# Two gated cross-attention layers with quantised feed-forward and top-1 experts

A Trainium2 kernel in Tile, and a series of changes to it. Each change is traced through the code, then its result is given.

The kernel keeps the 2048 token rows in four `xg` tiles and passes them through a first cross-attention, a fake-quantised gated feed-forward, a second cross-attention with bias and mask, and a top-1 mixture of eight experts. TensorE does the products and transposes into PSUM, ScalarE and VectorE evacuate and do softmax, normalisation and quantisation, GpSimd builds the bias tiles, and the sync and scalar queues issue the loads. Each later phase opens its own pools on the bytes and banks that a closed phase gave back, while `const`, `xTp`, `xnp` and `small` stay open throughout and `akv` sits on the right side until `att.close()`. The scheduler derives every semaphore from the recorded accesses, and a tile's release depends on all its accesses. The SBUF page of the Trainium skill leaves about 208 KiB of a partition for tiles, and each tile is padded to a multiple of 32 bytes.

## The inputs

The reference program's inputs, by name, type and shape:

~~~text
x: float32 [2, 1024, 256]
ctx_1024: float32 [2, 77, 256]
mask_BxS2_bf0: bool [2, 77]
g_xattn: float32 [2]
g_ffn: float32 [2]
L0_xattn_Wq: float32 [256, 256]
L0_xattn_bq: float32 [256]
L0_xattn_Wk: float32 [256, 256]
L0_xattn_bk: float32 [256]
L0_xattn_Wv: float32 [256, 256]
L0_xattn_bv: float32 [256]
L0_ffn_w_gate: float32 [768, 256]
L0_ffn_w_up: float32 [768, 256]
L0_ffn_w_down: float32 [256, 768]
L1_xattn_Wq: float32 [256, 256]
L1_xattn_bq: float32 [256]
L1_xattn_Wk: float32 [256, 256]
L1_xattn_bk: float32 [256]
L1_xattn_Wv: float32 [256, 256]
L1_xattn_bv: float32 [256]
L1_xattn_Wo: float32 [256, 256]
L1_xattn_bo: float32 [256]
L1_xattn_logit_scale: float32 [16]
L1_xattn_bias_table: float32 [257, 16]
L1_ffn_w_red: float32 [256, 16]
L1_ffn_wg: float32 [8, 16]
L1_ffn_W1: float32 [8, 256, 512]
L1_ffn_b1: float32 [8, 512]
L1_ffn_W2: float32 [8, 512, 256]
L1_ffn_b2: float32 [8, 256]
~~~

## The kernel

This version passes the check below.

~~~python
from contextlib import ExitStack
import concourse.bass as bass
import concourse.tile as tile
from concourse import bass_isa, mybir
from concourse.masks import make_identity
from concourse._compat import with_exitstack
FP = mybir.dt.float32
BF = mybir.dt.bfloat16
U8 = mybir.dt.uint8
AF = mybir.ActivationFunctionType
ALU = mybir.AluOpType
AX = mybir.AxisListType
PSUM = bass.MemoryType.PSUM
P = 128
B, S, D = 2, 1024, 256
K = 77
NB = B * S // 512
NH, HD = 16, 16
H8 = 8
FF = 768
NF = FF // P
E, HID = 8, 512
NHC = HID // P
QMAX = 32767.0
EPS = 1e-5
FLT_MAX = 3.4028234663852886e38
MAGIC = 12582912.0
@with_exitstack
def flamingo_kernel(
    ctx: ExitStack,
    tc: tile.TileContext,
    x_in, ctx_r, mask_r, g_xattn, g_ffn,
    wq0, bq0, wk0, bk0, wv0, bv0,
    w_gate, w_up, w_down,
    wq1, bq1, wk1, bk1, wv1, bv1, wo1, bo1, logit_scale, bias_ext,
    w_red, wg, w1, b1, w2, b2,
    out,
):
    nc = tc.nc
    EXT = bias_ext.shape[1]
    const = ctx.enter_context(tc.tile_pool(name="const", bufs=1))
    xTp = ctx.enter_context(tc.tile_pool(name="xTp", bufs=NB))
    att = ctx.enter_context(ExitStack())
    akv = att.enter_context(tc.tile_pool(name="akv", bufs=1, side="right"))
    xnp = ctx.enter_context(tc.tile_pool(name="xnp", bufs=3))
    small = ctx.enter_context(tc.tile_pool(name="small", bufs=4))
    x_rows = x_in.rearrange("b (n t p) d -> (b n) p t d", t=4, p=P)
    out_rows = out.rearrange("b (n t p) d -> (b n) p t d", t=4, p=P)
    xg = []
    for g in range(NB):
        xt = const.tile([P, 4, D], FP, tag=f"x{g}", name=f"x{g}")
        xg.append(xt)
    ctxs = akv.tile([K, B, D], FP, tag="ctxs", name="ctxs")
    nc.scalar.dma_start(out=ctxs, in_=ctx_r.rearrange("b k d -> k b d"))
    nc.sync.dma_start(out=xg[0], in_=x_rows[0])
    nc.sync.dma_start(out=xg[1], in_=x_rows[1])
    def load_w(src, name):
        t = akv.tile([P, 2, D], FP, tag=name, name=name)
        nc.scalar.dma_start(out=t, in_=src.rearrange("(c p) o -> p c o", p=P))
        return t
    def load_col(src, name):
        t = akv.tile([P, 2], FP, tag=name, name=name)
        with nc.allow_non_contiguous_dma(reason="a bias of 256 elements, one per partition"):
            nc.scalar.dma_start(out=t, in_=src.rearrange("(c p) -> p c", p=P))
        return t
    def load_rows(src, n, rows, name):
        t = akv.tile([rows, n], FP, tag=name, name=name)
        nc.scalar.dma_start(out=t, in_=src.partition_broadcast(rows))
        return t
    wk0_s, wq0_s, wv0_s = load_w(wk0, "wk0"), load_w(wq0, "wq0"), load_w(wv0, "wv0")
    bk0_s, bq0_s = load_col(bk0, "bk0"), load_col(bq0, "bq0")
    bv0_s = load_rows(bv0, D, K, "bv0")
    gates = const.tile([P, 4], FP, tag="gates", name="gates")
    nc.scalar.dma_start(out=gates[:, 0:2], in_=g_xattn.partition_broadcast(P))
    nc.scalar.dma_start(out=gates[:, 2:4], in_=g_ffn.partition_broadcast(P))
    nc.sync.dma_start(out=xg[2], in_=x_rows[2])
    nc.sync.dma_start(out=xg[3], in_=x_rows[3])
    ident = const.tile([P, P], FP, tag="ident", name="ident")
    make_identity(nc, ident)
    eps_t = const.tile([P, 1], FP, tag="eps", name="eps_t")
    nc.gpsimd.memset(eps_t, EPS)
    hm = akv.tile([P, H8], FP, tag="hm", name="hm")
    nc.gpsimd.memset(hm, 1.0)
    nc.gpsimd.affine_select(out=hm, in_=hm, compare_op=ALU.is_ge, fill=0.0, base=0,
                            pattern=[[-HD, H8]], channel_multiplier=1)
    nc.gpsimd.affine_select(out=hm, in_=hm, compare_op=ALU.is_ge, fill=0.0, base=HD - 1,
                            pattern=[[HD, H8]], channel_multiplier=-1)
    em8 = const.tile([P, E], FP, tag="em8", name="em8")
    for e in range(E):
        nc.gpsimd.memset(em8[:, e : e + 1], float(e - E))
    tg = const.tile([P, 4], FP, tag="tg", name="tg")
    nc.scalar.activation(tg, gates, AF.Tanh)
    def layer_norm(b, psum, amax=None):
        st = small.tile([P, 8, 6], FP, tag="st", name="st")
        mv = small.tile([P, 8, 2], FP, tag="mv", name="mv")
        for i in range(8):
            xt = xg[2 * b + i // 4][:, i % 4, :]
            nc.vector.bn_stats(st[:, i, :], xt)
            nc.vector.bn_aggr(mv[:, i, :], st[:, i, :])
        std = small.tile([P, 8], FP, tag="std", name="std")
        nc.scalar.activation(std, mv[:, :, 1], AF.Sqrt, bias=eps_t)
        rstd = small.tile([P, 8], FP, tag="rstd", name="rstd")
        nc.vector.reciprocal(rstd, std)
        res = []
        for gg in range(2):
            xT = xTp.tile([P, 2, 512], FP, tag="xT", name="xT")
            for pr in range(2):
                tp = psum.tile([P, 2, 2, P], FP, tag="tr", name="ln_tp")
                for t in range(2):
                    i = gg * 4 + pr * 2 + t
                    xn = xnp.tile([P, D], FP, tag="xn", name="xn")
                    nc.vector.tensor_scalar(
                        xn, xg[2 * b + gg][:, pr * 2 + t, :], mv[:, i, 0:1], rstd[:, i : i + 1],
                        ALU.subtract, ALU.mult,
                    )
                    for c in range(2):
                        nc.tensor.transpose(tp[:, c, t, :], xn[:, c * P : (c + 1) * P], ident)
                nc.scalar.copy(
                    xT[:, :, pr * 256 : (pr + 1) * 256], tp.rearrange("p c t q -> p c (t q)")
                )
            if amax is not None:
                g = 2 * b + gg
                nc.vector.tensor_reduce(
                    amax[:, g : g + 1], xT, AX.XY, ALU.max, apply_absolute_value=True
                )
            res.append(xT)
        return res
    ffw = ctx.enter_context(ExitStack())
    wTp = ffw.enter_context(tc.tile_pool(name="wTp", bufs=1))
    wgT = wTp.tile([P, 2, FF], FP, tag="wgT", name="wgT")
    wuT = wTp.tile([P, 2, FF], FP, tag="wuT", name="wuT")
    wdT = wTp.tile([P, NF, D], FP, tag="wdT", name="wdT")
    with tc.tile_pool(name="a0", bufs=2) as ap, tc.tile_pool(name="wn", bufs=1, side="right") as wn, \
            tc.tile_pool(name="a0_mm", bufs=3, space=PSUM) as ps_mm, \
            tc.tile_pool(name="a0_tr", bufs=2, space=PSUM) as ps_tr, \
            tc.tile_pool(name="a0_sc", bufs=2, space=PSUM) as ps_sc:
        xT0 = [None] * NB
        xT0[0:2] = layer_norm(0, ps_tr)
        ctxT = akv.tile([P, 2, B, K], FP, tag="ctxT", name="ctxT")
        tpc = ps_tr.tile([P, 2, B, P], FP, tag="tr", name="tpc")
        for c in range(2):
            for b in range(B):
                nc.tensor.transpose(
                    tpc[:, c, b, :K], ctxs[:, b, c * P : (c + 1) * P], ident[:K, :K]
                )
        nc.vector.tensor_copy(ctxT, tpc[:, :, :, :K])
        def keys(wk, dc):
            kp = ps_mm.tile([P, 512], FP, tag="mm", name="kp")
            for c in range(2):
                nc.tensor.matmul(
                    kp[:, : B * K],
                    lhsT=wk[:, c, dc * P : (dc + 1) * P],
                    rhs=ctxT[:, c].rearrange("p b k -> p (b k)"),
                    start=(c == 0), stop=(c == 1),
                )
            return kp
        def values(wv, bv, v):
            for b in range(B):
                vp = ps_mm.tile([P, 512], FP, tag="mm", name="vp")
                for c in range(2):
                    nc.tensor.matmul(
                        vp[:K, :D], lhsT=ctxT[:, c, b, :], rhs=wv[:, c, :],
                        start=(c == 0), stop=(c == 1),
                    )
                nc.vector.tensor_tensor(v[:, b, :], vp[:K, :D], bv, ALU.add)
        kT0 = akv.tile([P, 2, B, K], FP, tag="kT0", name="kT0")
        for dc in range(2):
            kp = keys(wk0_s, dc)
            nc.vector.tensor_scalar(
                kT0[:, dc].rearrange("p b k -> p (b k)"), kp[:, : B * K],
                bk0_s[:, dc : dc + 1], None, ALU.add,
            )
        v0 = akv.tile([K, B, D], FP, tag="v0", name="v0")
        values(wv0_s, bv0_s, v0)
        wg_n = wn.tile([P, NF, D], FP, tag="wg_n", name="wg_n")
        nc.sync.dma_start(out=wg_n, in_=w_gate.rearrange("(i p) h -> p i h", p=P))
        wu_n = wn.tile([P, NF, D], FP, tag="wu_n", name="wu_n")
        nc.sync.dma_start(out=wu_n, in_=w_up.rearrange("(i p) h -> p i h", p=P))
        wd_n = wn.tile([P, 2, FF], FP, tag="wd_n", name="wd_n")
        nc.sync.dma_start(out=wd_n, in_=w_down.rearrange("(c p) i -> p c i", p=P))
        wk1_s, wq1_s, wv1_s, wo1_s = (
            load_w(wk1, "wk1"), load_w(wq1, "wq1"), load_w(wv1, "wv1"), load_w(wo1, "wo1"))
        bk1_s, bq1_s = load_col(bk1, "bk1"), load_col(bq1, "bq1")
        bv1_s = load_rows(bv1, D, K, "bv1")
        bo1_s = load_rows(bo1, D, P, "bo1")
        ls = akv.tile([P, 2, H8], FP, tag="ls", name="ls")
        nc.scalar.dma_start(
            out=ls.rearrange("p c h -> p (c h)"), in_=logit_scale.partition_broadcast(P))
        m_u8 = akv.tile([P, B, K], U8, tag="m_u8", name="m_u8")
        nc.scalar.dma_start(
            out=m_u8.rearrange("p b k -> p (b k)"),
            in_=mask_r.rearrange("b k -> (b k)").partition_broadcast(P))
        def attention0(b):
            for gg in range(2):
                g = 2 * b + gg
                qT = ap.tile([P, 2, 512], FP, tag="qT", name="qT")
                for dc in range(2):
                    qp = ps_mm.tile([P, 512], FP, tag="mm", name="qp")
                    for c in range(2):
                        nc.tensor.matmul(
                            qp, lhsT=wq0_s[:, c, dc * P : (dc + 1) * P], rhs=xT0[g][:, c, :],
                            start=(c == 0), stop=(c == 1),
                        )
                    nc.scalar.activation(
                        qT[:, dc, :], qp, AF.Identity, bias=bq0_s[:, dc : dc + 1])
                sp = ps_sc.tile([P, 4, P], FP, tag="sc", name="sp")
                for t in range(4):
                    for dc in range(2):
                        nc.tensor.matmul(
                            sp[:, t, :K], lhsT=qT[:, dc, t * P : (t + 1) * P], rhs=kT0[:, dc, b, :],
                            start=(dc == 0), stop=(dc == 1),
                        )
                mx = small.tile([P, 4], FP, tag="mx", name="mx")
                nc.vector.tensor_reduce(mx, sp[:, :, :K], AX.X, ALU.max)
                es = ap.tile([P, 4, K], FP, tag="es", name="es")
                nc.vector.tensor_tensor(
                    es, sp[:, :, :K], mx.unsqueeze(2).to_broadcast([P, 4, K]), ALU.subtract)
                nc.scalar.activation(es, es, AF.Exp, scale=1.0 / 16.0)
                sm = small.tile([P, 4], FP, tag="sm", name="sm")
                nc.vector.tensor_reduce(sm, es, AX.X, ALU.add)
                rs = small.tile([P, 4], FP, tag="rs", name="rs")
                nc.vector.reciprocal(rs, sm)
                nc.vector.tensor_scalar(rs, rs, tg[:, 0:1], None, ALU.mult)
                tp = ps_tr.tile([P, 4, P], FP, tag="tr", name="a0_tp")
                for t in range(4):
                    nc.tensor.transpose(tp[:K, t, :], es[:, t, :], ident)
                eT = ap.tile([K, 4, P], FP, tag="eT", name="eT")
                nc.scalar.copy(eT, tp[:K])
                for pr in range(2):
                    op = ps_mm.tile([P, 2, D], FP, tag="mm", name="op")
                    for t in range(2):
                        nc.tensor.matmul(
                            op[:, t, :], lhsT=eT[:, pr * 2 + t, :], rhs=v0[:, b, :],
                            start=True, stop=True)
                    for t in range(2):
                        i = pr * 2 + t
                        nc.vector.scalar_tensor_tensor(
                            xg[g][:, i, :], op[:, t, :], rs[:, i : i + 1], xg[g][:, i, :],
                            ALU.mult, ALU.add)
        attention0(0)
        amax_x = const.tile([P, NB], FP, tag="amax_x", name="amax_x")
        xT0[2:4] = layer_norm(1, ps_tr)
        attention0(1)
        def dequant(w, n):
            nb = n // 32
            wb = w.rearrange("p (n k) -> p n k", k=32)
            s = small.tile([P, 24], FP, tag="lp_s", name="lp_s")
            r = small.tile([P, 24], FP, tag="lp_r", name="lp_r")
            nc.vector.tensor_reduce(s[:, :nb], wb, AX.X, ALU.max, apply_absolute_value=True)
            nc.vector.tensor_scalar(s[:, :nb], s[:, :nb], 1.0 / 7.0, 1e-12, ALU.mult, ALU.max)
            nc.vector.reciprocal(r[:, :nb], s[:, :nb])
            nc.vector.tensor_tensor(wb, wb, r[:, :nb].unsqueeze(2).to_broadcast([P, nb, 32]), ALU.mult)
            nc.vector.tensor_scalar(w, w, MAGIC, MAGIC, ALU.add, ALU.subtract)
            nc.vector.tensor_tensor(wb, wb, s[:, :nb].unsqueeze(2).to_broadcast([P, nb, 32]), ALU.mult)
        for nat, wT in ((wu_n, wuT), (wg_n, wgT)):
            for i in range(NF):
                dequant(nat[:, i, :], D)
            for c in range(2):
                for i0 in (0, 4):
                    n = min(4, NF - i0)
                    tp = ps_tr.tile([P, 4, P], FP, tag="tr", name="w_tp")
                    for i in range(n):
                        nc.tensor.transpose(tp[:, i, :], nat[:, i0 + i, c * P : (c + 1) * P], ident)
                    nc.scalar.copy(
                        wT[:, c, i0 * P : (i0 + n) * P], tp[:, :n].rearrange("p i q -> p (i q)"))
        for c in range(2):
            dequant(wd_n[:, c, :], FF)
        for i0 in range(0, NF, 2):
            tp = ps_tr.tile([P, 2, 2, P], FP, tag="tr", name="wd_tp")
            for i in range(2):
                for c in range(2):
                    nc.tensor.transpose(
                        tp[:, i, c, :], wd_n[:, c, (i0 + i) * P : (i0 + i + 1) * P], ident)
            nc.scalar.copy(wdT[:, i0 : i0 + 2, :], tp.rearrange("p i c q -> p i (c q)"))
        lsm = small.tile([P, 2, H8], FP, tag="lsm", name="lsm")
        nc.vector.tensor_tensor(lsm, ls, hm.unsqueeze(1).to_broadcast([P, 2, H8]), ALU.mult)
        hs = akv.tile([P, 2], FP, tag="hs", name="hs")
        nc.vector.tensor_reduce(hs, lsm, AX.X, ALU.add)
        nc.scalar.activation(hs, hs, AF.Exp)
        nc.vector.tensor_scalar(hs, hs, 4.0, 0.25, ALU.min, ALU.mult)
        neg = akv.tile([P, B, K], FP, tag="neg", name="neg")
        keep = akv.tile([P, B, K], FP, tag="keep", name="keep")
        nc.vector.tensor_scalar(keep, m_u8, -1.0, 1.0, ALU.mult, ALU.add)
        nc.vector.tensor_scalar(neg, m_u8, -FLT_MAX, None, ALU.mult)
        kbd = akv.tile([P, 2, B, H8, K], FP, tag="kbd", name="kbd")
        for dc in range(2):
            kp = keys(wk1_s, dc)
            kh = ap.tile([P, B, K], FP, tag="kh", name="kh")
            khf = kh.rearrange("p b k -> p (b k)")
            nc.vector.tensor_scalar(
                khf, kp[:, : B * K], bk1_s[:, dc : dc + 1], hs[:, dc : dc + 1], ALU.add, ALU.mult)
            nc.vector.tensor_tensor(kh, kh, keep, ALU.mult)
            for b in range(B):
                nc.vector.tensor_tensor(
                    kbd[:, dc, b],
                    kh[:, b, :].unsqueeze(1).to_broadcast([P, H8, K]),
                    hm.unsqueeze(2).to_broadcast([P, H8, K]),
                    ALU.mult,
                )
        v1 = akv.tile([K, B, D], FP, tag="v1", name="v1")
        values(wv1_s, bv1_s, v1)
        nc.vector.tensor_scalar(bo1_s, bo1_s, tg[:, 1:2], None, ALU.mult)
        xT1 = layer_norm(0, ps_tr, amax_x) + layer_norm(1, ps_tr, amax_x)
    def act_scale(acc):
        m = small.tile([P, 1], FP, tag="q_m", name="q_m")
        nc.vector.tensor_reduce(m, acc, AX.X, ALU.max)
        am = small.tile([P, 1], FP, tag="q_am", name="q_am")
        nc.gpsimd.partition_all_reduce(am, m, P, bass_isa.ReduceOp.max)
        sc = const.tile([P, 2], FP, tag=f"q_sc{act_scale.n}", name="q_sc")
        act_scale.n += 1
        nc.vector.tensor_scalar(sc[:, 0:1], am, 1.0 / QMAX, 1e-12, ALU.mult, ALU.max)
        nc.vector.reciprocal(sc[:, 1:2], sc[:, 0:1])
        return sc
    act_scale.n = 0
    def quantize(t, sc):
        nc.scalar.activation(t, t, AF.Copy, bias=MAGIC, scale=sc[:, 1:2])
    def dequantize(t, sc):
        nc.vector.tensor_scalar(t, t, MAGIC, sc[:, 0:1], ALU.subtract, ALU.mult)
    with tc.tile_pool(name="ff", bufs=1, reuse_waits="tile") as fp, tc.tile_pool(name="fs", bufs=2, reuse_waits="tile") as fs, \
            tc.tile_pool(name="f_mm", bufs=4, reuse_waits="tile", space=PSUM) as ps_mm, \
            tc.tile_pool(name="f_tr", bufs=2, reuse_waits="tile", space=PSUM) as ps_tr:
        sx = act_scale(amax_x)
        for g in range(NB):
            quantize(xT1[g], sx)
            dequantize(xT1[g], sx)
        ups = [fp.tile([P, NB, 512], FP, tag=f"up{i}", name=f"up{i}") for i in range(NF)]
        gas = [fp.tile([P, NB, 512], FP, tag=f"ga{i}", name=f"ga{i}") for i in range(NF)]
        amax = [const.tile([P, NF], FP, tag=f"amax{j}", name=f"amax{j}") for j in range(4)]
        def abs_max(j, i, t):
            nc.vector.tensor_reduce(
                amax[j][:, i : i + 1], t, AX.XY, ALU.max, apply_absolute_value=True)
        for j, (dst, wT) in enumerate(((gas, wgT), (ups, wuT))):
            for i in range(NF):
                for g in range(NB):
                    mp = ps_mm.tile([P, 512], FP, tag="mm", name="mp")
                    for c in range(2):
                        nc.tensor.matmul(
                            mp, lhsT=wT[:, c, i * P : (i + 1) * P], rhs=xT1[g][:, c, :],
                            start=(c == 0), stop=(c == 1),
                        )
                    nc.scalar.copy(dst[i][:, g, :], mp)
                abs_max(j, i, dst[i])
            if j == 0:
                sg = act_scale(amax[0])
        su = act_scale(amax[1])
        for i in range(NF):
            ga = gas[i]
            quantize(ga, sg)
            dequantize(ga, sg)
            for hh in range(2):
                gh = ga[:, 2 * hh : 2 * hh + 2, :]
                sig = fs.tile([P, 2, 512], FP, tag="sig", name="sig")
                nc.scalar.activation(sig, gh, AF.Sigmoid)
                nc.scalar.activation(sig, sig, AF.Copy, bias=MAGIC, scale=65536.0)
                nc.vector.tensor_scalar(sig, sig, MAGIC + 65535.0, MAGIC, ALU.min, ALU.subtract)
                nc.vector.scalar_tensor_tensor(
                    gh, sig, 1.0 / 65536.0, gh, ALU.mult, ALU.mult)
            abs_max(2, i, ga)
        s2 = act_scale(amax[2])
        for i in range(NF):
            quantize(ups[i], su)
            dequantize(ups[i], su)
        for i in range(NF):
            quantize(gas[i], s2)
            dequantize(gas[i], s2)
            nc.vector.tensor_tensor(gas[i], gas[i], ups[i], ALU.mult)
            abs_max(3, i, gas[i])
        so = act_scale(amax[3])
        for i in range(NF):
            quantize(gas[i], so)
            dequantize(gas[i], so)
        for g in range(NB):
            for pr in range(2):
                dp = ps_mm.tile([P, 2, D], FP, tag="mm", name="dp")
                for t in range(2):
                    col = (pr * 2 + t) * P
                    for i in range(NF):
                        nc.tensor.matmul(
                            dp[:, t, :], lhsT=gas[i][:, g, col : col + P], rhs=wdT[:, i, :],
                            start=(i == 0), stop=(i == NF - 1),
                        )
                for t in range(2):
                    xt = xg[g][:, pr * 2 + t, :]
                    nc.vector.scalar_tensor_tensor(
                        xt, dp[:, t, :], tg[:, 2:3], xt, ALU.mult, ALU.add)
        xT2 = layer_norm(0, ps_tr) + layer_norm(1, ps_tr)
    ffw.close()
    moe = ctx.enter_context(tc.tile_pool(name="moe", bufs=1, reuse_waits="tile"))
    w1_s = moe.tile([P, E, 2, HID], FP, tag="w1", name="w1_s")
    with tc.tile_pool(name="bias", bufs=1, reuse_waits="tile") as bp, tc.tile_pool(name="a1", bufs=2, reuse_waits="tile") as ap, \
            tc.tile_pool(name="a1_sc", bufs=2, reuse_waits="tile", space=PSUM) as ps_sc, \
            tc.tile_pool(name="a1_tr", bufs=2, reuse_waits="tile", space=PSUM) as ps_tr, \
            tc.tile_pool(name="a1_mm", bufs=2, reuse_waits="tile", space=PSUM) as ps_mm:
        btiles = [[None] * 3 for _ in range(B)]
        for i in range(3):
            raw = bp.tile([P, NH, K], FP, tag="braw", name=f"braw{i}")
            nc.sync.dma_start(
                out=raw, in_=bass.AP(bias_ext.tensor, P * i, [[1, P], [EXT, NH], [1, K]]))
            for b in range(B):
                bt = bp.tile([P, NH, K], FP, tag=f"bt{b}{i}", name=f"bt{b}{i}")
                nc.gpsimd.tensor_tensor(
                    bt, raw, keep[:, b, :].unsqueeze(1).to_broadcast([P, NH, K]), ALU.mult)
                nc.gpsimd.tensor_tensor(
                    bt, bt, neg[:, b, :].unsqueeze(1).to_broadcast([P, NH, K]), ALU.add)
                btiles[b][i] = bt
        for e in range(E):
            nc.sync.dma_start(
                out=w1_s[:, e], in_=w1[e].rearrange("(c p) h -> p c h", p=P))
        w_red_s = moe.tile([P, 2, 16], FP, tag="w_red", name="w_red_s")
        nc.scalar.dma_start(out=w_red_s, in_=w_red.rearrange("(c p) g -> p c g", p=P))
        wg_s = moe.tile([E, 16], FP, tag="wg", name="wg_s")
        nc.scalar.dma_start(out=wg_s, in_=wg)
        b1_s = moe.tile([P, HID], FP, tag="b1", name="b1_s")
        nc.gpsimd.memset(b1_s, 0.0)
        nc.scalar.dma_start(out=b1_s[:E, :], in_=b1)
        b2_s = moe.tile([P, D], FP, tag="b2", name="b2_s")
        nc.gpsimd.memset(b2_s, 0.0)
        nc.scalar.dma_start(out=b2_s[:E, :], in_=b2)
        def attention1(b):
            for gg in range(2):
                g = 2 * b + gg
                qT = ap.tile([P, 2, 512], FP, tag="qT", name="qT1")
                for dc in range(2):
                    qp = ps_mm.tile([P, 512], FP, tag="mm", name="qp1")
                    for c in range(2):
                        nc.tensor.matmul(
                            qp, lhsT=wq1_s[:, c, dc * P : (dc + 1) * P], rhs=xT2[g][:, c, :],
                            start=(c == 0), stop=(c == 1),
                        )
                    nc.scalar.activation(
                        qT[:, dc, :], qp, AF.Identity, bias=bq1_s[:, dc : dc + 1])
                for pr in range(2):
                    rs = small.tile([P, 2, NH], FP, tag="rs1", name="rs1")
                    op = ps_mm.tile([P, 2, D], FP, tag="mm", name="op1")
                    for t in range(2):
                        i = pr * 2 + t
                        bt = btiles[b][min(gg * 4 + i, 2)]
                        es = ap.tile([P, NH, K], FP, tag="es", name="es1")
                        for dc in range(2):
                            sp = ps_sc.tile([P, 2, 512], FP, tag="sc", name="sp1")
                            for hh in range(2):
                                nc.tensor.matmul(
                                    sp[:, hh, : 4 * K],
                                    lhsT=qT[:, dc, i * P : (i + 1) * P],
                                    rhs=kbd[:, dc, b, 4 * hh : 4 * hh + 4, :].rearrange(
                                        "p h k -> p (h k)"),
                                    start=True, stop=True,
                                )
                            hsl = slice(dc * H8, (dc + 1) * H8)
                            nc.vector.tensor_tensor(
                                es[:, hsl, :].rearrange("p (a h) k -> p a (h k)", a=2),
                                sp[:, :, : 4 * K],
                                bt[:, hsl, :].rearrange("p (a h) k -> p a (h k)", a=2),
                                ALU.add,
                            )
                        mx = small.tile([P, NH], FP, tag="mx1", name="mx1")
                        nc.vector.tensor_reduce(mx, es, AX.X, ALU.max)
                        nc.vector.tensor_tensor(
                            es, es, mx.unsqueeze(2).to_broadcast([P, NH, K]), ALU.subtract)
                        nc.scalar.activation(es, es, AF.Exp)
                        nc.vector.tensor_reduce(rs[:, t, :], es, AX.X, ALU.add)
                        eT = ap.tile([K, NH, P], FP, tag="eT", name="eT1")
                        for q4 in range(4):
                            tp = ps_tr.tile([P, 4, P], FP, tag="tr", name="a1_tp")
                            for h in range(4):
                                nc.tensor.transpose(tp[:K, h, :], es[:, q4 * 4 + h, :], ident)
                            nc.scalar.copy(eT[:, q4 * 4 : q4 * 4 + 4, :], tp[:K])
                        for h in range(NH):
                            nc.tensor.matmul(
                                op[:, t, h * HD : (h + 1) * HD],
                                lhsT=eT[:, h, :], rhs=v1[:, b, h * HD : (h + 1) * HD],
                                start=True, stop=True,
                            )
                    nc.vector.reciprocal(rs, rs)
                    an = ap.tile([P, 2 * NH, HD], FP, tag="an", name="an")
                    nc.vector.tensor_tensor(
                        an, op.rearrange("p t (h d) -> p (t h) d", d=HD),
                        rs.rearrange("p t h -> p (t h)").unsqueeze(2).to_broadcast(
                            [P, 2 * NH, HD]),
                        ALU.mult,
                    )
                    anf = an.rearrange("p (t h) d -> p t (h d)", t=2)
                    tp = ps_tr.tile([P, 2, 2, P], FP, tag="tr", name="an_tp")
                    for t in range(2):
                        for c in range(2):
                            nc.tensor.transpose(
                                tp[:, t, c, :], anf[:, t, c * P : (c + 1) * P], ident)
                    aT = ap.tile([P, 2, 2, P], FP, tag="aT", name="aT")
                    nc.scalar.copy(aT, tp)
                    yp = ps_mm.tile([P, 2, D], FP, tag="mm", name="yp")
                    for t in range(2):
                        for c in range(2):
                            nc.tensor.matmul(
                                yp[:, t, :], lhsT=aT[:, t, c, :], rhs=wo1_s[:, c, :],
                                start=(c == 0), stop=(c == 1),
                            )
                    for t in range(2):
                        xt = xg[g][:, pr * 2 + t, :]
                        nc.gpsimd.tensor_tensor(xt, xt, bo1_s, ALU.add)
                        nc.vector.scalar_tensor_tensor(
                            xt, yp[:, t, :], tg[:, 1:2], xt, ALU.mult, ALU.add)
        attention1(0)
        attention1(1)
        xT3 = layer_norm(0, ps_tr) + layer_norm(1, ps_tr)
    att.close()
    with tc.tile_pool(name="rt", bufs=1, reuse_waits="tile", side="right") as rp, tc.tile_pool(name="ex", bufs=2, reuse_waits="tile", side="right") as xp:
        w2_s = rp.tile([P, E, NHC, D], FP, tag="w2", name="w2_s")
        for e in range(E):
            nc.sync.dma_start(
                out=w2_s[:, e], in_=w2[e].rearrange("(c p) o -> p c o", p=P))
        ohT = rp.tile([P, NB * 512], FP, tag="ohT", name="ohT")
        nc.gpsimd.memset(ohT, 0.0)
        ohb = rp.tile([P, NB * 512], BF, tag="ohb", name="ohb")
        sel = rp.tile([P, E, P], BF, tag="sel", name="sel")
        nc.vector.tensor_copy(sel, ident[:, :E].unsqueeze(2).to_broadcast([P, E, P]))
        wgT_s = rp.tile([16, E], FP, tag="wgT_s", name="wgT_s")
        fac = rp.tile([P, NB, 4], FP, tag="fac", name="fac")
        with tc.tile_pool(name="r_mm", bufs=2, reuse_waits="tile", space=PSUM) as ps_mm, \
                tc.tile_pool(name="r_l", bufs=2, reuse_waits="tile", space=PSUM) as ps_l:
            sq = small.tile([E, 16], FP, tag="wg_sq", name="wg_sq")
            nc.vector.tensor_tensor(sq, wg_s, wg_s, ALU.mult)
            nrm = small.tile([E, 1], FP, tag="wg_nrm", name="wg_nrm")
            nc.vector.tensor_reduce(nrm, sq, AX.X, ALU.add)
            nc.scalar.activation(nrm, nrm, AF.Sqrt)
            nc.vector.tensor_scalar(nrm, nrm, 1e-4, None, ALU.max)
            nc.vector.reciprocal(nrm, nrm)
            nc.vector.tensor_scalar(wg_s, wg_s, nrm, None, ALU.mult)
            wtp = ps_l.tile([16, E], FP, tag="l", name="wtp")
            nc.tensor.matmul(wtp, lhsT=wg_s, rhs=ident[:E, :E], start=True, stop=True)
            nc.vector.tensor_copy(wgT_s, wtp)
            for g in range(NB):
                rp_ = ps_mm.tile([16, 512], FP, tag="mm", name="xr")
                for c in range(2):
                    nc.tensor.matmul(
                        rp_, lhsT=w_red_s[:, c, :], rhs=xT3[g][:, c, :],
                        start=(c == 0), stop=(c == 1))
                xr = xp.tile([16, 512], FP, tag="xr", name="xr_s")
                nc.scalar.copy(xr, rp_)
                lp = ps_l.tile([P, 4, E], FP, tag="l", name="lp")
                for t in range(4):
                    nc.tensor.matmul(
                        lp[:, t, :], lhsT=xr[:, t * P : (t + 1) * P], rhs=wgT_s,
                        start=True, stop=True)
                lg = small.tile([P, 4, E], FP, tag="lg", name="lg")
                nc.vector.tensor_copy(lg, lp)
                lm = small.tile([P, 4], FP, tag="lm", name="lm")
                nc.vector.tensor_reduce(lm, lg, AX.X, ALU.max)
                lmb = lm.unsqueeze(2).to_broadcast([P, 4, E])
                ex = small.tile([P, 4, E], FP, tag="ex", name="ex")
                nc.vector.tensor_tensor(ex, lg, lmb, ALU.subtract)
                nc.scalar.activation(ex, ex, AF.Exp)
                sm = small.tile([P, 4], FP, tag="sm", name="sm3")
                nc.vector.tensor_reduce(sm, ex, AX.X, ALU.add)
                nc.vector.reciprocal(sm, sm)
                nc.vector.tensor_scalar(fac[:, g, :], sm, tg[:, 3:4], None, ALU.mult)
                em8b = em8.unsqueeze(1).to_broadcast([P, 4, E])
                eq = small.tile([P, 4, E], FP, tag="eq", name="eq")
                nc.vector.tensor_tensor(eq, lg, lmb, ALU.is_equal)
                nc.vector.tensor_tensor(eq, eq, em8b, ALU.mult)
                ix = small.tile([P, 4], FP, tag="ix", name="ix")
                nc.vector.tensor_reduce(ix, eq, AX.X, ALU.min)
                oh = small.tile([P, 4, E], FP, tag="oh", name="oh")
                nc.vector.tensor_tensor(
                    oh, em8b, ix.unsqueeze(2).to_broadcast([P, 4, E]), ALU.is_equal)
                op = ps_mm.tile([E, 4, P], FP, tag="mm", name="oh_tp")
                for t in range(4):
                    nc.tensor.matmul(
                        op[:, t, :], lhsT=oh[:, t, :], rhs=ident, start=True, stop=True)
                nc.vector.tensor_copy(
                    ohT[:E, g * 512 : (g + 1) * 512], op.rearrange("e t q -> e (t q)"))
                nc.vector.tensor_copy(
                    ohb[:, g * 512 : (g + 1) * 512], ohT[:, g * 512 : (g + 1) * 512])
        with tc.tile_pool(name="m_h", bufs=1, reuse_waits="tile", space=PSUM) as ps_h, \
                tc.tile_pool(name="m_o", bufs=1, reuse_waits="tile", space=PSUM) as ps_o, \
                tc.tile_pool(name="m_b", bufs=2, reuse_waits="tile", space=PSUM) as ps_b:
            for g in range(NB):
                cols = slice(g * 512, (g + 1) * 512)
                mk = xp.tile([P, E, 512], BF, tag="mk", name="mk")
                hp = [ps_h.tile([P, 512], FP, tag=f"h{c}", name=f"h{c}") for c in range(NHC)]
                for e in range(E):
                    mp = ps_b.tile([P, 512], FP, tag="b", name="mkp")
                    nc.tensor.matmul(
                        mp, lhsT=sel[:, e, :], rhs=ohb[:, cols], start=True, stop=True)
                    nc.scalar.copy(mk[:, e, :], mp)
                    xm = xp.tile([P, 2, 512], FP, tag="xm", name="xm")
                    nc.vector.tensor_tensor(
                        xm, xT3[g], mk[:, e, :].unsqueeze(1).to_broadcast([P, 2, 512]), ALU.mult)
                    for hc in range(NHC):
                        for c in range(2):
                            nc.tensor.matmul(
                                hp[hc], lhsT=w1_s[:, e, c, hc * P : (hc + 1) * P],
                                rhs=xm[:, c, :], start=(e == 0 and c == 0), stop=False)
                gT = xp.tile([P, NHC, 512], FP, tag="gT", name="gT")
                for hc in range(NHC):
                    nc.tensor.matmul(
                        hp[hc], lhsT=b1_s[:, hc * P : (hc + 1) * P], rhs=ohT[:, cols],
                        start=False, stop=True)
                    nc.scalar.activation(gT[:, hc, :], hp[hc], AF.Gelu)
                yp = [ps_o.tile([P, 512], FP, tag=f"o{c}", name=f"o{c}") for c in range(2)]
                for e in range(E):
                    gm = xp.tile([P, NHC, 512], FP, tag="gm", name="gm")
                    nc.vector.tensor_tensor(
                        gm, gT, mk[:, e, :].unsqueeze(1).to_broadcast([P, NHC, 512]), ALU.mult)
                    for c in range(2):
                        for hc in range(NHC):
                            nc.tensor.matmul(
                                yp[c], lhsT=w2_s[:, e, hc, c * P : (c + 1) * P],
                                rhs=gm[:, hc, :], start=(e == 0 and hc == 0), stop=False)
                yT = xp.tile([P, 2, 512], FP, tag="yT", name="yT")
                for c in range(2):
                    nc.tensor.matmul(
                        yp[c], lhsT=b2_s[:, c * P : (c + 1) * P], rhs=ohT[:, cols],
                        start=False, stop=True)
                    nc.scalar.copy(yT[:, c, :], yp[c])
                for pr in range(2):
                    tp = ps_b.tile([P, 2, D], FP, tag="b", name="y_tp")
                    for t in range(2):
                        col = (pr * 2 + t) * P
                        for c in range(2):
                            nc.tensor.transpose(
                                tp[:, t, c * P : (c + 1) * P], yT[:, c, col : col + P], ident)
                    for t in range(2):
                        i = pr * 2 + t
                        xt = xg[g][:, i, :]
                        nc.vector.scalar_tensor_tensor(
                            xt, tp[:, t, :], fac[:, g, i : i + 1], xt, ALU.mult, ALU.add)
                nc.sync.dma_start(out=out_rows[g], in_=xg[g])
_NAMES = [
    "x", "ctx", "mask", "g_xattn", "g_ffn",
    "L0_xattn_Wq", "L0_xattn_bq", "L0_xattn_Wk", "L0_xattn_bk", "L0_xattn_Wv", "L0_xattn_bv",
    "L0_ffn_w_gate", "L0_ffn_w_up", "L0_ffn_w_down",
    "L1_xattn_Wq", "L1_xattn_bq", "L1_xattn_Wk", "L1_xattn_bk", "L1_xattn_Wv", "L1_xattn_bv",
    "L1_xattn_Wo", "L1_xattn_bo", "L1_xattn_logit_scale", "bias_ext",
    "L1_ffn_w_red", "L1_ffn_wg", "L1_ffn_W1", "L1_ffn_b1", "L1_ffn_W2", "L1_ffn_b2",
]
def kernel(**inputs):
    import numpy as _np
    import concourse.bacc as _bacc
    from concourse.bass_utils import run_bass_kernel_spmd as _run
    laid = {k: _np.asarray(v) for k, v in inputs.items()}
    laid["ctx"] = laid.pop("ctx_1024")[:, ::-1, :]
    laid["mask"] = laid.pop("mask_BxS2_bf0")[:, ::-1]
    table = laid.pop("L1_xattn_bias_table")
    rows = 128 + K
    laid["bias_ext"] = _np.pad(
        table[:rows][::-1].T, ((0, 0), (0, 3 * P + K - 1 - rows)), mode="edge")
    nc = _bacc.Bacc("TRN2", target_bir_lowering=False, num_devices=1)
    arrays, args = {}, []
    for name in _NAMES:
        a = _np.ascontiguousarray(laid[name])
        arrays[f"in_{name}_dram"] = a
        args.append(nc.dram_tensor(
            f"in_{name}_dram", a.shape, mybir.dt.from_np(a.dtype), kind="ExternalInput").ap())
    args.append(nc.dram_tensor("out_0_dram", (B, S, D), FP, kind="ExternalOutput").ap())
    with tile.TileContext(nc) as tc:
        flamingo_kernel(tc, *args)
    r = _run(nc, [arrays], core_ids=[0])
    return r.results[0]["out_0_dram"]
~~~

## The check

Each version is built for the chip and then run in the instruction-level simulator with its race detector on. The run must end, and the outputs must be finite and agree with the reference within bounds. A version can fail by a data race (a PSUM bank conflict among them), a semaphore race, a deadlock, NaN or inf, wrong values, a read of memory that it has not written, or a refusal by the build. The simulator fills memory that was never written with NaN and refuses most reads of bytes that still belong to an earlier tile. Tile gives a tile its slot at its first write; tiles of one tag take their slots in the order in which the code first writes them, while other ready work may be reordered; a deadlock over slots is found when the kernel is built.

## Change 1, to the kernel above

~~~diff
--- before.py
+++ after.py
@@ -502,8 +502,7 @@
         attention1(0)
         attention1(1)
         xT3 = layer_norm(0, ps_tr) + layer_norm(1, ps_tr)
-    att.close()
-    with tc.tile_pool(name="rt", bufs=1, reuse_waits="tile", side="right") as rp, tc.tile_pool(name="ex", bufs=2, reuse_waits="tile", side="right") as xp:
+    with tc.tile_pool(name="rt", bufs=1) as rp, tc.tile_pool(name="ex", bufs=2) as xp:
         w2_s = rp.tile([P, E, NHC, D], FP, tag="w2", name="w2_s")
         for e in range(E):
             nc.sync.dma_start(
@@ -515,8 +514,8 @@
         nc.vector.tensor_copy(sel, ident[:, :E].unsqueeze(2).to_broadcast([P, E, P]))
         wgT_s = rp.tile([16, E], FP, tag="wgT_s", name="wgT_s")
         fac = rp.tile([P, NB, 4], FP, tag="fac", name="fac")
-        with tc.tile_pool(name="r_mm", bufs=2, reuse_waits="tile", space=PSUM) as ps_mm, \
-                tc.tile_pool(name="r_l", bufs=2, reuse_waits="tile", space=PSUM) as ps_l:
+        with tc.tile_pool(name="r_mm", bufs=2, space=PSUM) as ps_mm, \
+                tc.tile_pool(name="r_l", bufs=2, space=PSUM) as ps_l:
             sq = small.tile([E, 16], FP, tag="wg_sq", name="wg_sq")
             nc.vector.tensor_tensor(sq, wg_s, wg_s, ALU.mult)
             nrm = small.tile([E, 1], FP, tag="wg_nrm", name="wg_nrm")
~~~

The change removes `att.close()`, so `akv` stays open through the last phase; it moves `rt` and `ex` to the default side and drops `reuse_waits="tile"` from them and from `r_mm` and `r_l`. Two things are to be checked: whether `akv`, `moe`, `rt` and `ex` fit together in a partition, and whether first writes in the four pools wait for earlier users of their bytes.

Per partition, `const` holds 16.94 KiB, `xTp` 16, `xnp` 3, `small` 6.25 and `moe` 35.19, of which `w1_s` alone is 32. `akv`, no longer closed, holds 36.72, so 114.09 KiB is taken before the last phase opens. `rt` adds 32 KiB for `w2_s`, 8 for `ohT`, 4 for `ohb`, 2 for `sel` and 96 bytes more, which makes 160.19.

`ex` has `bufs=2` over `mk` 8, `xr` 2, `xm` 4, `gT` 8, `gm` 8 and `yT` 4 KiB: 34 doubled is 68. The sum is 228.2 KiB against about 208. The two sides share one partition, so moving a pool from one to the other gains nothing. `rt` still fits; `ex` does not.

On the waits: `rt` and `ex` would lie over bytes of `bias` and `a1`, and `r_mm` and `r_l` over banks of the `a1_*` pools. That block ends before these pools open, and each release depends on all accesses, so no order is broken there. Space is assigned at build time, so the build refuses `ex`.

Verdict: the build refuses it.

Result: the version was refused by the build.

~~~text
ValueError: Not enough space for pool "ex" with 68 kb per partition, max_allocated=0 in MemoryType.SB. There was 47.65625 kb per partition left
  Pool allocated at kernel.py:505
  line 655, in kernel: flamingo_kernel(tc, *args)
~~~

## Change 2, to the kernel above

~~~diff
--- before.py
+++ after.py
@@ -130,13 +130,13 @@
     wgT = wTp.tile([P, 2, FF], FP, tag="wgT", name="wgT")
     wuT = wTp.tile([P, 2, FF], FP, tag="wuT", name="wuT")
     wdT = wTp.tile([P, NF, D], FP, tag="wdT", name="wdT")
-    with tc.tile_pool(name="a0", bufs=2) as ap, tc.tile_pool(name="wn", bufs=1, side="right") as wn, \
+    with tc.tile_pool(name="a0", bufs=2) as ap, tc.tile_pool(name="wn", bufs=1) as wn, \
             tc.tile_pool(name="a0_mm", bufs=3, space=PSUM) as ps_mm, \
             tc.tile_pool(name="a0_tr", bufs=2, space=PSUM) as ps_tr, \
             tc.tile_pool(name="a0_sc", bufs=2, space=PSUM) as ps_sc:
         xT0 = [None] * NB
         xT0[0:2] = layer_norm(0, ps_tr)
-        ctxT = akv.tile([P, 2, B, K], FP, tag="ctxT", name="ctxT")
+        ctxT = const.tile([P, 2, B, K], FP, tag="ctxT", name="ctxT")
         tpc = ps_tr.tile([P, 2, B, P], FP, tag="tr", name="tpc")
         for c in range(2):
             for b in range(B):
@@ -163,14 +163,14 @@
                         start=(c == 0), stop=(c == 1),
                     )
                 nc.vector.tensor_tensor(v[:, b, :], vp[:K, :D], bv, ALU.add)
-        kT0 = akv.tile([P, 2, B, K], FP, tag="kT0", name="kT0")
+        kT0 = const.tile([P, 2, B, K], FP, tag="kT0", name="kT0")
         for dc in range(2):
             kp = keys(wk0_s, dc)
             nc.vector.tensor_scalar(
                 kT0[:, dc].rearrange("p b k -> p (b k)"), kp[:, : B * K],
                 bk0_s[:, dc : dc + 1], None, ALU.add,
             )
-        v0 = akv.tile([K, B, D], FP, tag="v0", name="v0")
+        v0 = const.tile([K, B, D], FP, tag="v0", name="v0")
         values(wv0_s, bv0_s, v0)
         wg_n = wn.tile([P, NF, D], FP, tag="wg_n", name="wg_n")
         nc.sync.dma_start(out=wg_n, in_=w_gate.rearrange("(i p) h -> p i h", p=P))
@@ -639,7 +639,7 @@
     from concourse.bass_utils import run_bass_kernel_spmd as _run
     laid = {k: _np.asarray(v) for k, v in inputs.items()}
     laid["ctx"] = laid.pop("ctx_1024")[:, ::-1, :]
-    laid["mask"] = laid.pop("mask_BxS2_bf0")[:, ::-1]
+    laid["mask"] = laid.pop("mask_BxS2_bf0")[:, ::-1].astype(_np.bool_, copy=False)
     table = laid.pop("L1_xattn_bias_table")
     rows = 128 + K
     laid["bias_ext"] = _np.pad(
@@ -648,6 +648,8 @@
     arrays, args = {}, []
     for name in _NAMES:
         a = _np.ascontiguousarray(laid[name])
+        if a.dtype == _np.bool_:
+            a = a.view(_np.uint8)
         arrays[f"in_{name}_dram"] = a
         args.append(nc.dram_tensor(
             f"in_{name}_dram", a.shape, mybir.dt.from_np(a.dtype), kind="ExternalInput").ap())
~~~

The change moves `wn` to the default side, puts `ctxT`, `kT0` and `v0` in `const` instead of `akv`, and passes a boolean mask as uint8. Two things are to be checked: whether `ff` and `fs` tiles placed over `wn`'s bytes wait for the last reads of `wg_n`, `wu_n` and `wd_n`, and whether the larger `const` fits beside every later pool.

`wg_n`, `wu_n` and `wd_n` are loaded on the sync queue, rewritten by `dequant`, and read last by the transposes into `w_tp` and `wd_tp`. All of that stands inside the block that opens `wn`. When it closes, `ff` starts above `wTp`, where `a0` started, and its twelve 8 KiB tiles cover the 15.69 KiB of `a0` and the 18 KiB of `wn`; `fs` lies beyond them. The first write of an `ff` tile is `nc.scalar.copy(dst[i][:, g, :], mp)`. In tile mode it waits for the release of the tiles under it, which depends on those transposes. They are all earlier lines, so the wait points backwards.

`ctxT` and `kT0` take 1,248 bytes each and `v0` 2,048, so `const` grows by 4.44 KiB to 21.38 and `akv` shrinks equally. The feed-forward phase keeps its sum of 200.91 KiB. The last phase, without `akv`, reaches 195.91. Both stay under 208, and each new tag has its own slot.

The mask arrives as uint8, the dtype of `m_u8`, with its order kept by `ascontiguousarray`.

Verdict: it passes the check.

Result: the version passed the check.

## Change 3, to the kernel above

~~~diff
--- before.py
+++ after.py
@@ -183,10 +183,10 @@
         bk1_s, bq1_s = load_col(bk1, "bk1"), load_col(bq1, "bq1")
         bv1_s = load_rows(bv1, D, K, "bv1")
         bo1_s = load_rows(bo1, D, P, "bo1")
-        ls = akv.tile([P, 2, H8], FP, tag="ls", name="ls")
+        ls = const.tile([P, 2, H8], FP, tag="ls", name="ls")
         nc.scalar.dma_start(
             out=ls.rearrange("p c h -> p (c h)"), in_=logit_scale.partition_broadcast(P))
-        m_u8 = akv.tile([P, B, K], U8, tag="m_u8", name="m_u8")
+        m_u8 = const.tile([P, B, K], U8, tag="m_u8", name="m_u8")
         nc.scalar.dma_start(
             out=m_u8.rearrange("p b k -> p (b k)"),
             in_=mask_r.rearrange("b k -> (b k)").partition_broadcast(P))
@@ -274,15 +274,15 @@
             nc.scalar.copy(wdT[:, i0 : i0 + 2, :], tp.rearrange("p i c q -> p i (c q)"))
         lsm = small.tile([P, 2, H8], FP, tag="lsm", name="lsm")
         nc.vector.tensor_tensor(lsm, ls, hm.unsqueeze(1).to_broadcast([P, 2, H8]), ALU.mult)
-        hs = akv.tile([P, 2], FP, tag="hs", name="hs")
+        hs = const.tile([P, 2], FP, tag="hs", name="hs")
         nc.vector.tensor_reduce(hs, lsm, AX.X, ALU.add)
         nc.scalar.activation(hs, hs, AF.Exp)
         nc.vector.tensor_scalar(hs, hs, 4.0, 0.25, ALU.min, ALU.mult)
-        neg = akv.tile([P, B, K], FP, tag="neg", name="neg")
-        keep = akv.tile([P, B, K], FP, tag="keep", name="keep")
+        neg = const.tile([P, B, K], FP, tag="neg", name="neg")
+        keep = const.tile([P, B, K], FP, tag="keep", name="keep")
         nc.vector.tensor_scalar(keep, m_u8, -1.0, 1.0, ALU.mult, ALU.add)
         nc.vector.tensor_scalar(neg, m_u8, -FLT_MAX, None, ALU.mult)
-        kbd = akv.tile([P, 2, B, H8, K], FP, tag="kbd", name="kbd")
+        kbd = const.tile([P, 2, B, H8, K], FP, tag="kbd", name="kbd")
         for dc in range(2):
             kp = keys(wk1_s, dc)
             kh = ap.tile([P, B, K], FP, tag="kh", name="kh")
@@ -639,7 +639,7 @@
     from concourse.bass_utils import run_bass_kernel_spmd as _run
     laid = {k: _np.asarray(v) for k, v in inputs.items()}
     laid["ctx"] = laid.pop("ctx_1024")[:, ::-1, :]
-    laid["mask"] = laid.pop("mask_BxS2_bf0")[:, ::-1]
+    laid["mask"] = laid.pop("mask_BxS2_bf0")[:, ::-1].astype(_np.bool_, copy=False)
     table = laid.pop("L1_xattn_bias_table")
     rows = 128 + K
     laid["bias_ext"] = _np.pad(
@@ -648,6 +648,8 @@
     arrays, args = {}, []
     for name in _NAMES:
         a = _np.ascontiguousarray(laid[name])
+        if a.dtype == _np.bool_:
+            a = a.view(_np.uint8)
         arrays[f"in_{name}_dram"] = a
         args.append(nc.dram_tensor(
             f"in_{name}_dram", a.shape, mybir.dt.from_np(a.dtype), kind="ExternalInput").ap())
~~~

The change moves `ls`, `m_u8`, `hs`, `neg`, `keep` and `kbd` from `akv` to `const` and passes the mask as a uint8 view of a boolean array. Two things are to be checked: whether the larger `const` fits beside `moe`, `rt` and `ex`, and whether `rt` and `ex` tiles wait for the last readers of what remains in `akv`.

The moved tiles take 64 bytes for `ls`, 160 for `m_u8`, 32 for `hs`, 640 each for `neg` and `keep`, and 9,856 for `kbd`: 11,392 bytes, or 11.13 KiB. `const` becomes 28.06 KiB. Beside `rt` and `ex` stand `const`, `xTp` 16, `xnp` 3, `small` 6.25 and `moe` 35.19; with 46.09 and 68 the sum is 202.59 KiB, under about 208. While `akv` is open the bytes only change pool, so the feed-forward phase stays at 200.91.

`akv` keeps 25.59 KiB. Its late readers are the matmuls on `wq1_s`, `v1` and `wo1_s`, the activation with `bq1_s` and the GpSimd add of `bo1_s`, all in the two `attention1` calls before `att.close()`. `rt` and `ex` are in tile mode, so a first write such as the DMA into `w2_s` waits for the releases of the tiles it covers. None of those readers needs a transfer queued behind `w2_s` on sync, so no circle forms.

The uint8 view matches `m_u8`, and its bytes are 0 or 1.

Verdict: it passes the check.

Result: the version passed the check.

## Change 4, on top of change 3

~~~diff
--- before.py
+++ after.py
@@ -183,10 +183,10 @@
         bk1_s, bq1_s = load_col(bk1, "bk1"), load_col(bq1, "bq1")
         bv1_s = load_rows(bv1, D, K, "bv1")
         bo1_s = load_rows(bo1, D, P, "bo1")
-        ls = const.tile([P, 2, H8], FP, tag="ls", name="ls")
+        ls = akv.tile([P, 2, H8], FP, tag="ls", name="ls")
         nc.scalar.dma_start(
             out=ls.rearrange("p c h -> p (c h)"), in_=logit_scale.partition_broadcast(P))
-        m_u8 = const.tile([P, B, K], U8, tag="m_u8", name="m_u8")
+        m_u8 = akv.tile([P, B, K], U8, tag="m_u8", name="m_u8")
         nc.scalar.dma_start(
             out=m_u8.rearrange("p b k -> p (b k)"),
             in_=mask_r.rearrange("b k -> (b k)").partition_broadcast(P))
@@ -297,7 +297,7 @@
                     hm.unsqueeze(2).to_broadcast([P, H8, K]),
                     ALU.mult,
                 )
-        v1 = akv.tile([K, B, D], FP, tag="v1", name="v1")
+        v1 = const.tile([K, B, D], FP, tag="v1", name="v1")
         values(wv1_s, bv1_s, v1)
         nc.vector.tensor_scalar(bo1_s, bo1_s, tg[:, 1:2], None, ALU.mult)
         xT1 = layer_norm(0, ps_tr, amax_x) + layer_norm(1, ps_tr, amax_x)
@@ -639,7 +639,7 @@
     from concourse.bass_utils import run_bass_kernel_spmd as _run
     laid = {k: _np.asarray(v) for k, v in inputs.items()}
     laid["ctx"] = laid.pop("ctx_1024")[:, ::-1, :]
-    laid["mask"] = laid.pop("mask_BxS2_bf0")[:, ::-1].astype(_np.bool_, copy=False)
+    laid["mask"] = laid.pop("mask_BxS2_bf0")[:, ::-1]
     table = laid.pop("L1_xattn_bias_table")
     rows = 128 + K
     laid["bias_ext"] = _np.pad(
@@ -648,8 +648,6 @@
     arrays, args = {}, []
     for name in _NAMES:
         a = _np.ascontiguousarray(laid[name])
-        if a.dtype == _np.bool_:
-            a = a.view(_np.uint8)
         arrays[f"in_{name}_dram"] = a
         args.append(nc.dram_tensor(
             f"in_{name}_dram", a.shape, mybir.dt.from_np(a.dtype), kind="ExternalInput").ap())
~~~

The change returns `ls` and `m_u8` to `akv`, moves `v1` to `const`, and drops the mask's boolean cast and uint8 view. Two things are to be checked: whether `v1` keeps its bytes from `values` to the last matmul of `attention1` with `const` still fitting, and whether the uncast mask's DRAM tensor has the dtype that the DMA into `m_u8` needs.

`values` writes `v1` with two VectorE adds, one per batch, and `attention1` reads it as `rhs` in 16 heads times 16 row blocks, 256 matmuls. In `const` the tag `v1` occurs once with `bufs=1`, so no later tile takes that slot, and the read-after-write edge puts the adds first. `const` now holds 12.91 KiB more than in the kernel above: `hs` 32 bytes, `neg` and `keep` 640 each, `kbd` 9,856 and `v1` 2,048. The last phase sums to 204.38 KiB, under about 208, and the feed-forward phase to 200.91.

The host lines for the mask are again letter for letter those of the kernel above, as is the scalar-queue load into `m_u8`. The DMA page of the Trainium skill says that a transfer issued from ACT cannot cast. Since the kernel above builds and computes right values, `mybir.dt.from_np(a.dtype)` gives the check's mask a dtype that this load moves uncast. In `akv`, `m_u8` is last read by the writes of `keep` and `neg`, long before `att.close()`.

Verdict: it passes the check.

Result: the version passed the check.

## Change 5, on top of change 3

~~~diff
--- before.py
+++ after.py
@@ -170,7 +170,7 @@
                 kT0[:, dc].rearrange("p b k -> p (b k)"), kp[:, : B * K],
                 bk0_s[:, dc : dc + 1], None, ALU.add,
             )
-        v0 = akv.tile([K, B, D], FP, tag="v0", name="v0")
+        v0 = const.tile([K, B, D], FP, tag="v0", name="v0")
         values(wv0_s, bv0_s, v0)
         wg_n = wn.tile([P, NF, D], FP, tag="wg_n", name="wg_n")
         nc.sync.dma_start(out=wg_n, in_=w_gate.rearrange("(i p) h -> p i h", p=P))
@@ -278,11 +278,11 @@
         nc.vector.tensor_reduce(hs, lsm, AX.X, ALU.add)
         nc.scalar.activation(hs, hs, AF.Exp)
         nc.vector.tensor_scalar(hs, hs, 4.0, 0.25, ALU.min, ALU.mult)
-        neg = const.tile([P, B, K], FP, tag="neg", name="neg")
-        keep = const.tile([P, B, K], FP, tag="keep", name="keep")
+        neg = akv.tile([P, B, K], FP, tag="neg", name="neg")
+        keep = akv.tile([P, B, K], FP, tag="keep", name="keep")
         nc.vector.tensor_scalar(keep, m_u8, -1.0, 1.0, ALU.mult, ALU.add)
         nc.vector.tensor_scalar(neg, m_u8, -FLT_MAX, None, ALU.mult)
-        kbd = const.tile([P, 2, B, H8, K], FP, tag="kbd", name="kbd")
+        kbd = akv.tile([P, 2, B, H8, K], FP, tag="kbd", name="kbd")
         for dc in range(2):
             kp = keys(wk1_s, dc)
             kh = ap.tile([P, B, K], FP, tag="kh", name="kh")
~~~

The change moves `v0` from `akv` to `const` and returns `neg`, `keep` and `kbd` from `const` to `akv`. Two things are to be checked: whether `rt` and `ex` tiles written after `att.close()` wait for the last reads of `neg`, `keep` and `kbd`, and whether `const` with `v0` in it for the whole run fits beside every later pool.

`neg` is read by the six GpSimd adds that finish the `bt` tiles, and `keep` by six GpSimd multiplies and by the two VectorE multiplies on `kh`. `kbd` is read as `rhs` of 64 matmuls, four per row block, in the two `attention1` calls. Every one of these lines stands before `att.close()`. `rt` and `ex` open after it with `reuse_waits="tile"`, so a first write over those bytes, such as the DMA into `w2_s`, waits for releases that depend on all these accesses. The readers need nothing that is queued behind that write.

`const` holds `ls` 64 bytes, `m_u8` 160, `hs` 32 and now `v0` 2,048 beyond the kernel above: 2.25 KiB more, 19.19 in all, and `akv` is 34.47. With both open, the feed-forward phase sums to 200.91 KiB. In the last phase `const`, `xTp`, `xnp`, `small`, `moe`, `rt` and `ex` sum to 193.72. Both are under about 208. `v0` has its own tag in a pool that never closes, so no later tile takes its bytes.

Verdict: it passes the check.

Result: the version passed the check.
